# A change to a kernel

A Trainium2 kernel in raw Bass. Each change is traced through the code before it is run; then its result is given, and at the end why.

## The inputs

From the reference program:

~~~python
kernel_name = 'mk_prb_d1_jaxref_r4_e9b5a7'
_drawn_inputs = setup_inputs
def setup_inputs(seed: int=0):
    np.random.seed(seed)
    _w = jnp.asarray
    def _L0_attn_setup():
        import jax, jax.numpy as jnp
        import numpy as np
        D_MODEL = 256
        N_HEAD = 16
        SEQ = 512
        BATCH = 2
        key = jax.random.key(seed)
        x = jax.random.normal(key, (BATCH, SEQ, D_MODEL), dtype=jnp.float32)
        return {'x': x}
    _L0_attn_in = _L0_attn_setup()
    def _L0_ffn_setup():
        import jax, jax.numpy as jnp
        import numpy as np
        LORA_DIM = 16
        LORA_TOKEN_INDEX = 1
        B, S, D, H = (4, 512, 256, 1024)
        key = jax.random.key(seed)
        ks = jax.random.split(key, 6)
        x = jax.random.normal(ks[0], (B, S, D), dtype=jnp.float32)
        W1 = jax.random.normal(ks[1], (H, D), dtype=jnp.float32) * 0.02
        b1 = jnp.zeros((H,), dtype=jnp.float32)
        W2 = jax.random.normal(ks[2], (D, H), dtype=jnp.float32) * 0.02
        b2 = jnp.zeros((D,), dtype=jnp.float32)
        scale = jnp.asarray(0.001, dtype=jnp.float32)
        return {'x': x, 'W1': W1, 'b1': b1, 'W2': W2, 'b2': b2, 'scale': scale}
    _L0_ffn_in = _L0_ffn_setup()
    _d = {'L0_attn_x': _L0_attn_in['x'], 'L0_ffn_W1': _L0_ffn_in['W1'], 'L0_ffn_b1': _L0_ffn_in['b1'], 'L0_ffn_W2': _L0_ffn_in['W2'], 'L0_ffn_b2': _L0_ffn_in['b2'], 'L0_ffn_scale': _L0_ffn_in['scale']}
    _x0 = _d['L0_attn_x']
    _d['L0_attn_x'] = jax.random.normal(jax.random.fold_in(jax.random.key(seed), 1), (8, 1024, 256), dtype=_x0.dtype)
    del _x0
    return _d
def setup_inputs(seed=0):
    import zlib
    import numpy as np
    out = dict(_drawn_inputs(seed))
    spreads = {'L0_ffn_b1': (0.0, 0.313), 'L0_ffn_b2': (0.0, 0.1)}
    factors = {}
    for name, (base, spread) in spreads.items():
        noise = np.random.default_rng([zlib.crc32(name.encode()), seed]).standard_normal(out[name].shape)
        drawn = base * np.exp(spread * noise) if base else spread * noise
        out[name] = jnp.asarray(drawn.astype(out[name].dtype))
    for name, factor in factors.items():
        out[name] = (out[name] * factor).astype(out[name].dtype)
    return out
~~~

## The kernel

This version passes the check below. Parts that the changes do not touch are left out, as marked.

~~~python
from contextlib import ExitStack
import concourse.bass as bass
from concourse import mybir
FP32 = mybir.dt.float32
FP32R = mybir.dt.float32r
FP16 = mybir.dt.float16
I32 = mybir.dt.int32
ALU = mybir.AluOpType
ACT = mybir.ActivationFunctionType
B, S, D, HID = 8, 1024, 256, 1024
P = 128
HEADS, HD = 16, 16
NT = S // P
DT = D // P
MT = HID // P
BANK = 512
GH = 4
GROUPS = HEADS // GH
VW = 32
QSCALE = 1024.0
EXP_SCALE = HD ** -0.5 / QSCALE ** 2
EPS = 1e-5
CHUNK = 512
TB = CHUNK // P
NLORA = 4
HEAD_ROWS = 4 * HD
SLOTS = [
# ... lines 28 to 37 left out
NS = len(SLOTS)
HALF_DONE = (3, NS - 1)
SEQ = NS * GROUPS
ALL = B * SEQ
RING = 3
assert all(sum(n for _, _, n in segs) == BANK for segs in SLOTS)
assert sum(n for segs in SLOTS for _, _, n in segs) == sum(S - P * kb for kb in range(NT))
def columns(i):
    at = 0
    for kb, q0, n in SLOTS[i]:
        yield kb, q0, n, at, q0 == kb * P
        at += n
DIAG = [sum(c[4] for c in columns(i)) for i in range(NS)]
def masks_before(slot):
    return slot // NS * sum(DIAG) + sum(DIAG[:slot % NS])
PAIRS = SEQ // 2
BETWEEN = {
# ... lines 55 to 57 left out
BEHIND = {
# ... lines 59 to 71 left out
    13: [("ffn2", 1, 1, 12, 24, 0)],
    14: [("ffn2", 1, 2, 0, 8, 0)],
    15: [("ffn2", 1, 2, 8, 16, 0)],
    16: [("ffn2", 1, 2, 16, 24, 0)],
    17: [("ffn2", 1, 3, 0, 12, 0)],
}
FFN2_PASSES = 3 * MT
LN_STATS, LN_RSTD, LN_APPLY, ADD_B2 = 2, 3, (3, 4), (7, 9)
SCALE_ODD, ADD_M1, SPLIT_XT, SPLIT_M1, ADD_M2, COPY_V, SPLIT_M2 = 10, 10, 11, 12, 15, 16, 0
ADD_O = ((17, 0), (2, 1))
PIECES = 4
XT_USES = 4
def work_of(table, b, p):
    for what, *arg in table.get(p, ()):
        before = arg.pop() if what == "ffn2" else 0
        if what == "ffn2" and 0 <= b - before or what != "ffn2" and b < B and (what != "xn" or b + 1 < B):
            if b - before < B:
                yield what, b - before + (what == "xn"), *arg
def _uses():
    pieces = [("xn", 0, u) for u in range(XT_USES)]
# ... lines 92 to 95 left out
    bank, had, end = {}, [0, 0], {}
# ... lines 97 to 106 left out
USE = _uses()
assert len(USE) == XT_USES * B + B * (2 * MT + 2 * TB)
STACK_DMAS = 1 + GH // 2
STORE_DMAS = 3
def attention_ffn(nc, x, w1t, w2t, b1, b2, scale, out):
    ctx = ExitStack()
    with ctx:
        def sb(name, shape, dt=FP32):
            return ctx.enter_context(nc.sbuf_tensor(name, shape, dt))
        def pb(name, shape):
            return ctx.enter_context(nc.psum_tensor(name, shape, FP32))
        def sem(name):
            return ctx.enter_context(nc.semaphore(name))
        k_dram = nc.dram_tensor("k_dram", [B, HEADS, HD, 2, S], FP16, kind="Internal").ap()
        q_dram = nc.dram_tensor("q_dram", [B, HEADS, HD, 2, 2, S], FP16, kind="Internal").ap()
        o_dram = nc.dram_tensor("o_dram", [B, S, D], FP32, kind="Internal").ap()
        even_dram = nc.dram_tensor("even_dram", [B, 2 * NLORA, D], FP32, kind="Internal").ap()
        q_stack = sb("q_stack", [P, 2, 2, S], FP16)
        k_stack = sb("k_stack", [P, 2, 2, S], FP16)
        probs = sb("probs", [P, RING, GH, BANK])
        v_ones = sb("v_ones", [P, NT, HEADS, VW])
        xn = sb("xn", [P, NT, D])
# ... lines 129 to 132 left out
        xt_hi = sb("xt_hi", [P, DT, S], FP32R)
        xt_lo = sb("xt_lo", [P, DT, S], FP32R)
        xt_pair = sb("xt_pair", [P, 2, DT, S], FP16)
# ... lines 136 to 139 left out
        gelu = sb("gelu", [P, 2, CHUNK])
        g_hi = sb("g_hi", [P, MT, CHUNK], FP32R)
        g_lo = sb("g_lo", [P, MT, CHUNK], FP32R)
        even = sb("even", [P, 2 * NLORA, D])
        odd = sb("odd", [P, DT, 2 * NLORA])
        acc = sb("acc", [P, 2, NT, D])
        o_sb = sb("o_sb", [P, BANK])
        rden = sb("rden", [P, BANK // VW, 1])
        o_norm = sb("o_norm", [P, 2, BANK // VW, HD])
        o_tok = sb("o_tok", [P, TB, D])
        stats = sb("stats", [P, NT, 6])
        mean_var = sb("mean_var", [P, NT, 2])
        var_eps = sb("var_eps", [P, NT, 1])
        rstd = sb("rstd", [P, NT, 1])
        newton = sb("newton", [P, NT, 1])
        ident = sb("ident", [P, P])
        b1_sb = sb("b1_sb", [P, MT])
        b2_sb = sb("b2_sb", [P, D])
        scale_sb = sb("scale_sb", [P, 1])
        scores = pb("scores", [P, 2, 2 * BANK])
        o_ps = pb("o_ps", [P, 2, BANK])
        work = pb("work", [P, 2, BANK])
        consts_in, b1_in = sem("consts_in"), sem("b1_in")
        ident_zero, ident_made, v_ones_made = sem("ident_zero"), sem("ident_made"), sem("v_ones_made")
        x_in = [sem("x_in0"), sem("x_in1")]
        acc_in, w1_in, w2_in = sem("acc_in"), sem("w1_in"), sem("w2_in")
        stacks_in = [sem("stacks_in0"), sem("stacks_in1")]
        even_out, even_in, out_stored = sem("even_out"), sem("even_in"), sem("out_stored")
        group0_out, xn_half_ready = sem("group0_out"), sem("xn_half_ready")
        pair_out = [sem(f"pair_out{t}") for t in range(DT)]
        scores_ready, exp_done, masked, pv_done = sem("scores_ready"), sem("exp_done"), sem("masked"), sem("pv_done")
        o_evac = [sem("o_evac0"), sem("o_evac1")]
        o_normed, o_in = sem("o_normed"), sem("o_in")
        o_stored = [sem("o_stored0"), sem("o_stored1")]
        work_ready = sem("work_ready")
        work_free = [sem("work_free0"), sem("work_free1")]
        g_split, m2_added = sem("g_split"), sem("m2_added")
        w1_ready, w2_ready = sem("w1_ready"), sem("w2_ready")
        xn_ready, pair_ready, xt_split, v_ready = sem("xn_ready"), sem("pair_ready"), sem("xt_split"), sem("v_ready")
        acc_done = sem("acc_done")
        chain = sem("chain")
        block = ctx.enter_context(nc.Block())
        @block.sync
        def _(sp):
            def load_x(b):
                for half in range(2):
                    blocks = slice(NT // 2 * half, NT // 2 * (half + 1))
                    sp.dma_start(xn[:, blocks, :], x[b, :, :].rearrange("(t p) d -> p t d", p=P)[:, blocks, :])\
                      .then_inc(x_in[half], 16)
            def load_acc(b):
                sp.dma_start(acc[:, b % 2, :, :], x[b, :, :].rearrange("(t p) d -> p t d", p=P)).then_inc(acc_in, 16)
            def store_acc(b, half):
                blocks = slice(TB * half, TB * (half + 1))
                sp.wait_ge(acc_done, 2 * b + half + 1)
                sp.dma_start(out[b, :, :].rearrange("(t p) d -> p t d", p=P)[:, blocks, :], acc[:, b % 2, blocks, :])\
                  .then_inc(out_stored, 16)
            def load_w1():
                sp.dma_start(w1[:, :, :], w1t.rearrange("(t p) h -> p t h", p=P)).then_inc(w1_in, 16)
            def load_w2():
                sp.dma_start(w2, w2t.rearrange("(t p) o -> p t o", p=P)).then_inc(w2_in, 16)
            def store_even(b):
                sp.dma_start(even_dram[b, :, :], xn[1:1 + 4 * NLORA:2, 0, :]).then_inc(even_out, 16)
            def load_even(b):
                sp.wait_ge(even_out, 16 * b + 16)
                sp.dma_start(even[:, :, :], even_dram[b, :, :].partition_broadcast(P)).then_inc(even_in, 16)
            def store_heads(b, first, count, done):
                t, row = first * HD // P, first * HD % P
                heads, rows = slice(first, first + count), slice(row, row + count * HD)
                sp.dma_start(k_dram[b, heads, :, :, :].rearrange("h c a s -> (h c) a s"),
                             xt_pair[rows, :, t, :]).then_inc(done, 16)
                for part in range(2):
                    sp.dma_start(q_dram[b, heads, :, :, part, :].rearrange("h c a s -> (h c) a s"),
                                 xt_pair[rows, part, t, :].unsqueeze(1).broadcast_to([count * HD, 2, S]))\
                      .then_inc(done, 16)
            def load_stacks(b, g):
                sp.dma_start(q_stack[:, g % 2, :, :],
                             q_dram[b, GH * g:GH * (g + 1), :, :, :, :].rearrange("(u h) c a e s -> (h c a e) u s", h=2))\
                  .then_inc(stacks_in[g % 2], 16)
                for u in range(GH // 2):
                    first = GH * g + 2 * u
                    sp.dma_start(k_stack[:, g % 2, u, :],
                                 k_dram[b, first:first + 2, :, :, :].rearrange("h c a s -> (h c a) s").unsqueeze(1)
                                 .broadcast_to([HEAD_ROWS, 2, S])).then_inc(stacks_in[g % 2], 16)
            def store_o(b, g, half):
                sp.wait_ge(o_normed, 2 * (GROUPS * b + g) + half + 1)
                for j in range(GH):
                    col = HD * (GH * g + j)
                    sp.dma_start(o_dram[b, BANK * half:BANK * (half + 1), col:col + HD].rearrange("(a r) d -> r a d", r=VW),
                                 o_norm[VW * j:VW * (j + 1), half, :, :]).then_inc(o_stored[half], 16)
            def load_o(b, half):
                sp.wait_ge(o_stored[half], 16 * GH * GROUPS * (b + 1))
                if b or half:
                    sp.wait_ge(acc_done, 2 * b + half)
                sp.dma_start(o_tok[:, :, :], o_dram[b, BANK * half:BANK * (half + 1), :]
                             .rearrange("(t p) d -> p t d", p=P)).then_inc(o_in, 16)
            def scored(slots):
                sp.wait_ge(scores_ready, 2 * slots)
            load_x(0)
            sp.dma_start(scale_sb[:, :], scale.partition_broadcast(P)).then_inc(consts_in, 16)
            sp.dma_start(b2_sb[:, :], b2.partition_broadcast(P)).then_inc(consts_in, 16)
            sp.dma_start(b1_sb[:, :], b1).then_inc(b1_in, 16)
            load_w1()
            sp.wait_ge(xn_ready, 1)
            store_even(0)
            sp.wait_ge(pair_ready, 1)
            store_heads(0, 0, GH, group0_out)
            sp.wait_ge(group0_out, 16 * STORE_DMAS)
            load_stacks(0, 0)
            load_even(0)
            sp.wait_ge(xt_split, 1)
            load_w2()
            load_acc(0)
            store_heads(0, GH, GH, pair_out[0])
            for t in range(1, DT):
                sp.wait_ge(pair_ready, t + 1)
                store_heads(0, HEADS // DT * t, HEADS // DT, pair_out[t])
            for t in range(DT):
                sp.wait_ge(pair_out[t], 16 * STORE_DMAS)
            load_stacks(0, 1)
            for b in range(B):
                more = b + 1 < B
                if more:
                    sp.wait_ge(v_ready, GROUPS * (b + 1))
                    load_x(b + 1)
                    sp.wait_ge(w1_ready, b + 1)
# ... lines 265 to 273 left out
                if more:
                    if b:
                        sp.wait_ge(out_stored, 32 * b)
                    load_acc(b + 1)
                    sp.wait_ge(xn_ready, b + 2)
                    store_even(b + 1)
                    sp.wait_ge(m2_added, b + 1)
# ... lines 281 to 283 left out
                if more:
                    sp.wait_ge(pair_ready, DT * (b + 1) + 1)
                    store_heads(b + 1, 0, HEADS // DT, pair_out[0])
                scored(SEQ * b + 2 * NS)
                load_stacks(b, 3)
                store_o(b, 1, 1)
                if more:
                    sp.wait_ge(pair_ready, DT * (b + 1) + 2)
                    store_heads(b + 1, HEADS // DT, HEADS // DT, pair_out[1])
                store_o(b, 2, 0)
                if more:
                    sp.wait_ge(xt_split, b + 2)
                    load_w2()
                    for t in range(DT):
                        sp.wait_ge(pair_out[t], 16 * STORE_DMAS * (b + 2))
                    scored(SEQ * b + 3 * NS)
                    load_stacks(b + 1, 0)
# ... lines 301 to 309 left out
            store_acc(B - 1, 1)
            sp.wait_ge(out_stored, 32 * B)
        @block.gpsimd
        def _(pool):
            pool.memset(ident[:, :], 0.0).then_inc(ident_zero, 1)
            pool.memset(v_ones[:, :, :, HD:HD + 1], 1.0)
            pool.memset(v_ones[:, :, :, HD + 1:VW], 0.0).then_inc(v_ones_made, 1)
            pool.wait_ge(ident_zero, 1)
            pool.affine_select(out=ident[:, :], in_=ident[:, :], compare_op=ALU.not_equal, fill=1.0, base=0,
                               pattern=[[-1, P]], channel_multiplier=1).then_inc(ident_made, 1)
            for slot in range(ALL):
                if not DIAG[slot % NS]:
                    continue
                pool.wait_ge(exp_done, 2 * slot + 2)
                for _, _, _, at, diagonal in columns(slot % NS):
                    if diagonal:
                        blk = probs[:, slot % RING, :, at:at + P]
                        pool.affine_select(out=blk, in_=blk, compare_op=ALU.is_ge, fill=0.0, base=0,
                                           pattern=[[0, GH], [1, P]], channel_multiplier=-1).then_inc(masked, 1)
        @block.scalar
        def _(act):
            def exps(slot):
                for half in range(2):
                    act.wait_ge(scores_ready, 2 * slot + half + 1)
                    act.activation(probs[:, slot % RING, 2 * half:2 * half + 2, :].rearrange("p h q -> p (h q)"),
                                   scores[:, half, :], ACT.Exp, scale=EXP_SCALE).then_inc(exp_done, 1)
            def gelus(b, c):
                for m in range(MT):
                    bank, _, end = USE["ffn1", b, c, m]
                    done = MT * (2 * b + c) + m
                    act.wait_ge(work_ready, end + 1)
                    if done >= 2:
                        act.wait_ge(g_split, done - 1)
                    act.activation(gelu[:, m % 2, :], work[:, bank, :], ACT.Gelu,
                                   bias=b1_sb[:, m:m + 1]).then_inc(work_free[bank], 1)
            exps(0)
            exps(1)
            act.wait_ge(b1_in, 16)
            for b in range(B):
                for p in range(PAIRS):
                    slot = SEQ * b + 2 * p
                    for ahead in (slot + 2, slot + 3):
                        if ahead < ALL:
                            exps(ahead)
                    for what, of, *arg in work_of(BEHIND, b, p):
                        if what == "ffn1":
                            gelus(of, *arg)
        @block.tensor
        def _(pe):
            def bank_for(*piece):
                bank, had, _ = USE[piece]
                if had:
                    pe.wait_ge(work_free[bank], had)
                return bank
            def scores_of(slot):
                b, g, i = slot // SEQ, slot // NS % GROUPS, slot % NS
                if i == 0:
                    pe.wait_ge(stacks_in[g % 2], 16 * STACK_DMAS * (2 * b + g // 2 + 1))
                for half in range(2):
                    if 2 * slot + half >= 2:
                        pe.wait_ge(exp_done, 2 * slot + half - 1)
                    for kb, q0, n, at, _ in columns(i):
                        for h in range(2):
                            rows = slice(HEAD_ROWS * h, HEAD_ROWS * (h + 1))
                            last = pe.matmul(scores[:, half, h * BANK + at:h * BANK + at + n],
                                             k_stack[rows, g % 2, half, kb * P:(kb + 1) * P],
                                             q_stack[rows, g % 2, half, q0:q0 + n], start=at == 0, stop=True,
                                             skip_group_check=True)
                    last.then_inc(scores_ready, 1)
            def times_v(slot):
                b, g, i = slot // SEQ, slot // NS % GROUPS, slot % NS
                if i == 0:
                    pe.wait_ge(v_ready, GROUPS * b + g + 1)
                pe.wait_ge(exp_done, 2 * slot + 2)
                masks = masks_before(slot)
                for kb, q0, n, at, diagonal in columns(i):
                    half = q0 // BANK
                    if diagonal:
                        masks += 1
                        pe.wait_ge(masked, masks)
                    if kb == 0 and slot >= NS:
                        pe.wait_ge(o_evac[half], GROUPS * b + g)
                    for j in range(GH):
                        last = pe.matmul(o_ps[VW * j:VW * (j + 1), half, q0 % BANK:q0 % BANK + n],
                                         v_ones[:, kb, GH * g + j, :], probs[:, slot % RING, j, at:at + n],
                                         start=kb == 0, stop=True, skip_group_check=True)
                last.then_inc(pv_done, 1)
            def ffn1(b, c):
                tok = slice(CHUNK * c, CHUNK * (c + 1))
                if c == 0:
                    pe.wait_ge(w1_ready, b + 1)
                    pe.wait_ge(xt_split, b + 1)
                for m in range(MT):
                    hid = slice(P * m, P * (m + 1))
                    bank = bank_for("ffn1", b, c, m)
                    passes = [(w, xx, t) for t in range(DT) for w, xx in ((w1_hi, xt_hi), (w1_hi, xt_lo), (w1_lo, xt_hi))]
                    for n, (w, xx, t) in enumerate(passes):
                        last = pe.matmul(work[:, bank, :], w[:, t, hid], xx[:, t, tok],
                                         start=n == 0, stop=n == len(passes) - 1)
                    last.then_inc(work_ready, 1)
            def ffn2(b, c, tb, first, until):
                if first == 0 and tb == 0:
                    pe.wait_ge(w2_ready, b + 1)
                    pe.wait_ge(g_split, MT * (2 * b + c + 1))
                bank = bank_for("ffn2", b, c, tb) if first == 0 else USE["ffn2", b, c, tb][0]
                tok = slice(P * tb, P * (tb + 1))
                passes = [(gg, w, m) for m in range(MT) for gg, w in ((g_hi, w2_hi), (g_hi, w2_lo), (g_lo, w2_hi))]
                for n in range(first, until):
                    gg, w, m = passes[n]
                    last = pe.matmul(work[:, bank, 0:D], gg[:, m, tok], w[:, m, :],
                                     start=n == 0, stop=n == FFN2_PASSES - 1)
                if until == FFN2_PASSES:
                    last.then_inc(work_ready, 1)
            def transpose_xn(b, u):
                if b == 0 and u == 0:
                    pe.wait_ge(xn_half_ready, 1)
                else:
                    pe.wait_ge(xn_ready, b + 1)
                bank = bank_for("xn", b, u)
                for t in range(BANK // P):
                    last = pe.transpose(work[:, bank, P * t:P * (t + 1)],
                                        xn[:, 4 * (u % 2) + t, P * (u // 2):P * (u // 2 + 1)], ident[:, :])
                last.then_inc(work_ready, 1)
            pe.wait_ge(ident_made, 1)
            for u in range(XT_USES):
                transpose_xn(0, u)
            scores_of(0)
            scores_of(1)
            for b in range(B + 1):
                for p in range(PAIRS if b < B else 1):
                    slot = SEQ * b + 2 * p
                    if slot + 2 < ALL:
                        scores_of(slot + 2)
                    if slot < ALL:
                        times_v(slot)
# ... lines 445 to 457 left out
        def _(dve):
            links = [0]
            def link(ins):
                links[0] += 1
                ins.then_inc(chain, 1)
                dve.wait_ge(chain, links[0])
            def ln_stats(b):
                for t in range(NT):
                    if t % (NT // 2) == 0:
                        dve.wait_ge(x_in[t // (NT // 2)], 16 * b + 16)
                    ins = dve.bn_stats(stats[:, t, :], xn[:, t, :])
                link(ins)
                for t in range(NT):
                    ins = dve.bn_aggr(mean_var[:, t, :], stats[:, t, :])
                link(ins)
            def ln_rstd():
                link(dve.tensor_scalar(var_eps[:, :, :], mean_var[:, :, 1:2], EPS, None, ALU.add))
                link(dve.tensor_scalar(newton[:, :, :].bitcast(I32), var_eps[:, :, :].bitcast(I32), 1, None,
                                       ALU.logical_shift_right))
                link(dve.tensor_scalar(rstd[:, :, :].bitcast(I32), newton[:, :, :].bitcast(I32), -1.0,
                                       float(0x5F3759DF), ALU.mult, ALU.add))
                for _ in range(3):
                    link(dve.scalar_tensor_tensor(newton[:, :, :], rstd[:, :, :], -0.5, rstd[:, :, :], ALU.mult, ALU.mult))
                    link(dve.tensor_tensor(newton[:, :, :], newton[:, :, :], var_eps[:, :, :], ALU.mult))
                    link(dve.scalar_tensor_tensor(rstd[:, :, :], newton[:, :, :], 1.5, rstd[:, :, :], ALU.add, ALU.mult))
            def ln_apply(half, done):
                for t in range(NT // 2 * half, NT // 2 * (half + 1)):
                    ins = dve.tensor_scalar(xn[:, t, :], xn[:, t, :], mean_var[:, t, 0:1], rstd[:, t, :],
                                            ALU.subtract, ALU.mult)
                if done is not None:
                    ins.then_inc(done, 1)
            def evac_xt(b, u):
                bank, _, end = USE["xn", b, u]
                dve.wait_ge(work_ready, end + 1)
                dve.tensor_copy(xt[:, u // 2, BANK * (u % 2):BANK * (u % 2 + 1)], work[:, bank, :])\
                   .then_inc(work_free[bank], 1)
            def evacuated(*piece):
                bank, had, _ = USE[piece]
                dve.wait_ge(work_free[bank], had + 1)
            def split_pair(b, t):
                evacuated("xn", b, 2 * t)
                evacuated("xn", b, 2 * t + 1)
                dve.wait_ge(pair_out[t], 16 * STORE_DMAS * b)
                link(dve.tensor_scalar(xt_pair[:, 0, t, :], xt[:, t, :], QSCALE, None, ALU.mult))
                dve.scalar_tensor_tensor(xt_pair[:, 1, t, :], xt[:, t, :], QSCALE, xt_pair[:, 0, t, :],
                                         ALU.mult, ALU.subtract).then_inc(pair_ready, 1)
            def split(hi, lo, full, done):
                link(dve.tensor_copy(hi, full))
                dve.tensor_tensor(lo, full, hi.bitcast(FP32), ALU.subtract).then_inc(done, 1)
            def scale_odd():
                rows = xt[:, :, 2:2 + 4 * NLORA:2]
                link(dve.tensor_scalar(odd[:, :, :], rows, scale_sb[:, 0:1], None, ALU.mult))
# ... lines 510 to 518 left out
            def split_xt():
                split_pieces(xt_hi[:, :, :].rearrange("p t s -> p (t s)"), xt_lo[:, :, :].rearrange("p t s -> p (t s)"),
                             xt_w2[:, :], xt_split)
            def copy_v(g):
                dve.tensor_copy(v_ones[:, :, GH * g:GH * (g + 1), 0:HD],
                                xn[:, :, GH * HD * g:GH * HD * (g + 1)].rearrange("p t (h d) -> p t h d", h=GH))\
                   .then_inc(v_ready, 1)
            def add_m1(b):
                dve.wait_ge(w1_in, 16 * b + 16)
                dve.wait_ge(even_in, 16 * b + 16)
                for t in range(DT):
                    for i in range(NLORA):
                        part = w1[:, t, D * i:D * (i + 1)]
                        ins = dve.scalar_tensor_tensor(part, even[:, i, :], odd[:, t, i:i + 1], part, ALU.mult, ALU.add)
                link(ins)
            def split_m1():
                split_pieces(w1_hi[:, :, :].rearrange("p t h -> p (t h)"), w1_lo[:, :, :].rearrange("p t h -> p (t h)"),
                             w1[:, :, :].rearrange("p t h -> p (t h)"), w1_ready)
            def add_m2(b):
                dve.wait_ge(w2_in, 16 * b + 16)
                step = HID // D
                cols = D // NLORA
                w2_v = w2.rearrange("p (c t) o -> p c t o", t=DT)
                for t in range(DT):
                    for i in range(NLORA):
                        part = w2_v[:, :, t, cols * i:cols * (i + 1)]
                        ins = dve.scalar_tensor_tensor(
                            part, even[:, NLORA + i, :].rearrange("p (a c) -> p c a", c=step),
                            odd[:, t, NLORA + i:NLORA + i + 1], part, ALU.mult, ALU.add)
                ins.then_inc(m2_added, 1)
                dve.wait_ge(m2_added, b + 1)
            def split_m2():
                split_pieces(w2_hi[:, :, :].rearrange("p t o -> p (t o)"), w2_lo[:, :, :].rearrange("p t o -> p (t o)"),
                             xt_w2[:, :], w2_ready)
            def add_b2(b, half):
                dve.wait_ge(acc_in, 16 * b + 16)
                part = acc[:, b % 2, TB * half:TB * (half + 1), :]
                link(dve.tensor_tensor(part, part, b2_sb[:, :].unsqueeze(1).broadcast_to([P, TB, D]), ALU.add))
            def evac_o(slot):
                half = HALF_DONE.index(slot % NS)
                dve.wait_ge(pv_done, slot + 1)
                ins = dve.transpose(o_sb[:, :], o_ps[:, half, :])
                ins.then_inc(o_evac[half], 1)
                dve.wait_ge(o_evac[half], slot // NS + 1)
                o_t = o_sb[:, :].rearrange("p (a c) -> p a c", c=VW)
                link(dve.reciprocal(rden[:, :, :], o_t[:, :, HD:HD + 1]))
                dve.wait_ge(o_stored[half], 16 * GH * (slot // NS))
                dve.tensor_tensor(o_norm[:, half, :, :], o_t[:, :, 0:HD],
                                  rden[:, :, :].broadcast_to([P, BANK // VW, HD]), ALU.mult).then_inc(o_normed, 1)
                dve.wait_ge(o_normed, 2 * (slot // NS) + half + 1)
            def add_o(b, half):
                dve.wait_ge(o_in, 16 * (2 * b + half + 1))
                part = acc[:, b % 2, TB * half:TB * (half + 1), :]
                dve.tensor_tensor(part, part, o_tok[:, :, :], ALU.add).then_inc(acc_done, 1)
            def add_ffn(b, c, tb):
                bank, _, end = USE["ffn2", b, c, tb]
                dve.wait_ge(work_ready, end + 1)
                part = acc[:, b % 2, TB * c + tb, :]
                dve.tensor_tensor(part, part, work[:, bank, 0:D], ALU.add).then_inc(work_free[bank], 1)
                evacuated("ffn2", b, c, tb)
            def split_gelu(b, c):
                for m in range(MT):
                    evacuated("ffn1", b, c, m)
                    split(g_hi[:, m, :], g_lo[:, m, :], gelu[:, m % 2, :], g_split)
            dve.wait_ge(v_ones_made, 1)
            ln_stats(0)
            ln_rstd()
            ln_apply(0, xn_half_ready)
            ln_apply(1, xn_ready)
            for t in range(DT):
                for half in range(2):
                    dve.wait_ge(work_ready, 2 * t + half + 1)
                    tok = slice(BANK * half, BANK * (half + 1))
                    link(dve.tensor_scalar(xt_pair[:, 0, t, tok], work[:, half, :], QSCALE, None, ALU.mult))
                    ins = dve.scalar_tensor_tensor(xt_pair[:, 1, t, tok], work[:, half, :], QSCALE,
                                                   xt_pair[:, 0, t, tok], ALU.mult, ALU.subtract)
                ins.then_inc(pair_ready, 1)
                for half in range(2):
                    evac_xt(0, 2 * t + half)
            dve.wait_ge(xn_ready, 1)
            for g in range(GROUPS):
                copy_v(g)
            dve.wait_ge(consts_in, 32)
            for u in range(XT_USES):
                evacuated("xn", 0, u)
            scale_odd()
            split_xt()
            add_m1(0)
            split_m1()
            add_m2(0)
            split_m2()
            for b in range(B + 1):
                more = b + 1 < B
                for p in range(PAIRS if b < B else 1):
                    slot = SEQ * b + 2 * p
                    for s in (slot, slot + 1):
                        if s < ALL and s % NS in HALF_DONE:
                            evac_o(s)
                    if b == 0 and p == 2:
                        add_b2(0, 0)
                        add_b2(0, 1)
                    for what, of, *arg in work_of(BEHIND, b, p):
                        if what == "ffn1":
                            split_gelu(of, *arg)
                        elif what == "ffn2" and arg[3] == FFN2_PASSES:
                            add_ffn(of, *arg[:2])
                        elif what == "xn":
# ... lines 626 to 628 left out
                    for half in range(2):
                        at, later = ADD_O[half]
                        if p == at and 0 <= b - later < B:
                            add_o(b - later, half)
                    if p == SPLIT_M2 and 0 < b < B:
                        split_m2()
                    if more:
                        if p == LN_STATS:
                            ln_stats(b + 1)
                        if p == LN_RSTD:
                            ln_rstd()
                        if p == LN_APPLY[0]:
                            ln_apply(0, None)
                        if p == LN_APPLY[1]:
                            ln_apply(1, xn_ready)
                        if p in ADD_B2:
                            add_b2(b + 1, ADD_B2.index(p))
                        if p == SCALE_ODD:
                            scale_odd()
                        if p == SPLIT_XT:
                            split_xt()
                        if p == COPY_V:
                            for g in range(GROUPS - 1):
                                copy_v(g)
                        if p == ADD_M1:
                            add_m1(b + 1)
                        if p == SPLIT_M1:
                            split_m1()
                        if p == PAIRS - 1:
                            copy_v(GROUPS - 1)
                        if p == ADD_M2:
                            add_m2(b + 1)
            add_o(B - 1, 1)
def kernel(**inputs):
    import numpy as np
    import concourse.bacc as bacc
    from concourse.bass_utils import run_bass_kernel_spmd
    nc = bacc.Bacc("TRN2", target_bir_lowering=False, num_devices=1)
    arrays = {
        "x": np.ascontiguousarray(inputs["L0_attn_x"]),
        "w1t": np.ascontiguousarray(np.transpose(inputs["L0_ffn_W1"])),
        "w2t": np.ascontiguousarray(np.transpose(inputs["L0_ffn_W2"])),
        "b1": np.ascontiguousarray(np.transpose(np.reshape(inputs["L0_ffn_b1"], (MT, P)))),
        "b2": np.reshape(inputs["L0_ffn_b2"], (D,)),
        "scale": np.reshape(inputs["L0_ffn_scale"], (1,)),
    }
    args = [nc.dram_tensor(n, a.shape, mybir.dt.from_np(a.dtype), kind="ExternalInput").ap() for n, a in arrays.items()]
    args.append(nc.dram_tensor("out", (B, S, D), FP32, kind="ExternalOutput").ap())
    attention_ffn(nc, *args)
    r = run_bass_kernel_spmd(nc, [arrays], core_ids=[0])
    return r.results[0]["out"]
~~~

## The check

Each version is built for the chip and then run in the instruction-level simulator with its race detector on. The run must end, and the outputs must be finite and agree with the reference within bounds. A version can fail by a data race, a semaphore race, a deadlock, NaN or inf, wrong values, a read of memory that it has not written, or a refusal by the build. The simulator fills memory that was never written with NaN and refuses most reads of bytes that still belong to an earlier tile. The race detector takes semaphore waits and drains, with what follows from them, as order. Queue order serves between TensorE's matmuls and transposes, except in the row-tile case below; on another engine it does not order a compute instruction's write after an earlier compute instruction's read, whatever the distance. It also counts as data races, when nothing orders them, two engines on one PSUM bank and 32-partition quadrant, reads included; two matmuls from different row tiles of one tiling mode into one bank and quadrant; and two Pool instructions in which different Q7 cores both read or both write the same 16 partitions, the cores being counted from each operand's start partition. A wait on an engine's compute instruction covers its earlier compute instructions. Most reads of SBUF or PSUM bytes last written under another tensor's name are refused, padding included.

## Change 1, to the kernel above

~~~diff
--- before.py
+++ after.py
@@ -75,13 +75,36 @@
     16: [("ffn2", 1, 2, 16, 24, 0)],
     17: [("ffn2", 1, 3, 0, 12, 0)],
 }
+FIRST_BETWEEN = {
+    12: [("ffn2", 1, 0, 0, 12, 0)],
+}
+FIRST_BEHIND = {
+    4: [("ffn1", 0)],
+    6: [("ffn2", 0, 0, 0, 24, 0)],
+    7: [("ffn2", 0, 1, 0, 24, 0)],
+    8: [("ffn2", 0, 2, 0, 12, 0), ("xn", 0)],
+    9: [("ffn2", 0, 2, 12, 24, 0), ("xn", 1)],
+    10: [("ffn2", 0, 3, 0, 24, 0), ("xn", 2)],
+    11: [("xn", 3), ("ffn1", 1)],
+    12: [("ffn2", 1, 0, 12, 24, 0)],
+    13: [("ffn2", 1, 1, 0, 12, 0)],
+    14: [("ffn2", 1, 1, 12, 24, 0)],
+    15: [("ffn2", 1, 2, 0, 12, 0)],
+    16: [("ffn2", 1, 2, 12, 24, 0)],
+    17: [("ffn2", 1, 3, 0, 12, 0)],
+}
 FFN2_PASSES = 3 * MT
 LN_STATS, LN_RSTD, LN_APPLY, ADD_B2 = 2, 3, (3, 4), (7, 9)
 SCALE_ODD, ADD_M1, SPLIT_XT, SPLIT_M1, ADD_M2, COPY_V, SPLIT_M2 = 10, 10, 11, 12, 15, 16, 0
+FIRST_LN_STATS, FIRST_LN_RSTD, FIRST_LN_APPLY, FIRST_ADD_B2 = 5, 6, (6, 7), (8, 9)
+FIRST_SCALE_ODD, FIRST_ADD_M1, FIRST_SPLIT_XT, FIRST_SPLIT_M1, FIRST_ADD_M2, FIRST_COPY_V = 11, 11, 12, 13, 16, 15
+BOOT_XT, BOOT_ADD_M1, BOOT_SPLIT_M1, BOOT_ADD_M2, BOOT_SPLIT_M2 = 0, 1, 2, 3, 4
 ADD_O = ((17, 0), (2, 1))
 PIECES = 4
 XT_USES = 4
 def work_of(table, b, p):
+    if b == 0:
+        table = FIRST_BETWEEN if table is BETWEEN else FIRST_BEHIND
     for what, *arg in table.get(p, ()):
         before = arg.pop() if what == "ffn2" else 0
         if what == "ffn2" and 0 <= b - before or what != "ffn2" and b < B and (what != "xn" or b + 1 < B):
@@ -144,6 +167,7 @@
         odd = sb("odd", [P, DT, 2 * NLORA])
         acc = sb("acc", [P, 2, NT, D])
         o_sb = sb("o_sb", [P, BANK])
+        high = o_sb[:, :].bitcast(FP16).rearrange("p (w s) -> p w s", w=2)
         rden = sb("rden", [P, BANK // VW, 1])
         o_norm = sb("o_norm", [P, 2, BANK // VW, HD])
         o_tok = sb("o_tok", [P, TB, D])
@@ -153,6 +177,7 @@
         rstd = sb("rstd", [P, NT, 1])
         newton = sb("newton", [P, NT, 1])
         ident = sb("ident", [P, P])
+        low_rows = sb("low_rows", [P, 2])
         b1_sb = sb("b1_sb", [P, MT])
         b2_sb = sb("b2_sb", [P, D])
         scale_sb = sb("scale_sb", [P, 1])
@@ -160,12 +185,14 @@
         o_ps = pb("o_ps", [P, 2, BANK])
         work = pb("work", [P, 2, BANK])
         consts_in, b1_in = sem("consts_in"), sem("b1_in")
-        ident_zero, ident_made, v_ones_made = sem("ident_zero"), sem("ident_made"), sem("v_ones_made")
+        ident_zero, ident_made = sem("ident_zero"), sem("ident_made")
         x_in = [sem("x_in0"), sem("x_in1")]
         acc_in, w1_in, w2_in = sem("acc_in"), sem("w1_in"), sem("w2_in")
         stacks_in = [sem("stacks_in0"), sem("stacks_in1")]
         even_out, even_in, out_stored = sem("even_out"), sem("even_in"), sem("out_stored")
-        group0_out, xn_half_ready = sem("group0_out"), sem("xn_half_ready")
+        xn_half_ready, rstd_ready, low_rows_made = sem("xn_half_ready"), sem("rstd_ready"), sem("low_rows_made")
+        repeated = [sem("repeated0"), sem("repeated1")]
+        spread, high_made, boot_stacked = sem("spread"), sem("high_made"), sem("boot_stacked")
         pair_out = [sem(f"pair_out{t}") for t in range(DT)]
         scores_ready, exp_done, masked, pv_done = sem("scores_ready"), sem("exp_done"), sem("masked"), sem("pv_done")
         o_evac = [sem("o_evac0"), sem("o_evac1")]
@@ -178,6 +205,12 @@
         xn_ready, pair_ready, xt_split, v_ready = sem("xn_ready"), sem("pair_ready"), sem("xt_split"), sem("v_ready")
         acc_done = sem("acc_done")
         chain = sem("chain")
+        def dims_repeated(u, half):
+            dims = xn[:, TB * half:TB * (half + 1), 2 * HD * u:2 * HD * (u + 1)]
+            return (gelu[:, u, :].rearrange("p (t c r) -> p t c r", t=TB, r=4),
+                    dims.unsqueeze(3).broadcast_to([P, TB, 2 * HD, 4]))
+        def spread_bank(u, half):
+            return o_ps[:, u, :] if half else work[:, u, :]
         block = ctx.enter_context(nc.Block())
         @block.sync
         def _(sp):
@@ -235,24 +268,19 @@
             def scored(slots):
                 sp.wait_ge(scores_ready, 2 * slots)
             load_x(0)
+            load_w1()
             sp.dma_start(scale_sb[:, :], scale.partition_broadcast(P)).then_inc(consts_in, 16)
             sp.dma_start(b2_sb[:, :], b2.partition_broadcast(P)).then_inc(consts_in, 16)
             sp.dma_start(b1_sb[:, :], b1).then_inc(b1_in, 16)
-            load_w1()
-            sp.wait_ge(xn_ready, 1)
-            store_even(0)
-            sp.wait_ge(pair_ready, 1)
-            store_heads(0, 0, GH, group0_out)
-            sp.wait_ge(group0_out, 16 * STORE_DMAS)
-            load_stacks(0, 0)
-            load_even(0)
-            sp.wait_ge(xt_split, 1)
             load_w2()
             load_acc(0)
-            store_heads(0, GH, GH, pair_out[0])
-            for t in range(1, DT):
+            sp.wait_ge(xn_half_ready, 1)
+            store_even(0)
+            load_even(0)
+            for t in range(DT):
                 sp.wait_ge(pair_ready, t + 1)
-                store_heads(0, HEADS // DT * t, HEADS // DT, pair_out[t])
+                first = max(GH, HEADS // DT * t)
+                store_heads(0, first, HEADS // DT * (t + 1) - first, pair_out[t])
             for t in range(DT):
                 sp.wait_ge(pair_out[t], 16 * STORE_DMAS)
             load_stacks(0, 1)
@@ -313,10 +341,25 @@
         def _(pool):
             pool.memset(ident[:, :], 0.0).then_inc(ident_zero, 1)
             pool.memset(v_ones[:, :, :, HD:HD + 1], 1.0)
-            pool.memset(v_ones[:, :, :, HD + 1:VW], 0.0).then_inc(v_ones_made, 1)
+            pool.memset(v_ones[:, :, :, HD + 1:VW], 0.0)
             pool.wait_ge(ident_zero, 1)
             pool.affine_select(out=ident[:, :], in_=ident[:, :], compare_op=ALU.not_equal, fill=1.0, base=0,
                                pattern=[[-1, P]], channel_multiplier=1).then_inc(ident_made, 1)
+            pool.wait_ge(rstd_ready, 1)
+            for t in range(NT // 2, NT):
+                ins = pool.tensor_scalar(xn[:, t, :], xn[:, t, :], mean_var[:, t, 0:1], rstd[:, t, :],
+                                         ALU.subtract, ALU.mult)
+            ins.then_inc(xn_ready, 1)
+            pool.wait_ge(xn_ready, 1)
+            for u in range(GH // 2):
+                pool.wait_ge(spread, u + 1)
+                to, dims = dims_repeated(u, 1)
+                pool.tensor_copy(to, dims).then_inc(repeated[1], 1)
+            pool.wait_ge(xn_half_ready, 1)
+            for g in range(GROUPS):
+                pool.tensor_copy(v_ones[:, :, GH * g:GH * (g + 1), 0:HD],
+                                 xn[:, :, GH * HD * g:GH * HD * (g + 1)].rearrange("p t (h d) -> p t h d", h=GH))\
+                    .then_inc(v_ready, 1)
             for slot in range(ALL):
                 if not DIAG[slot % NS]:
                     continue
@@ -342,7 +385,23 @@
                         act.wait_ge(g_split, done - 1)
                     act.activation(gelu[:, m % 2, :], work[:, bank, :], ACT.Gelu,
                                    bias=b1_sb[:, m:m + 1]).then_inc(work_free[bank], 1)
+            def high_parts(half):
+                for u in range(GH // 2):
+                    k = GH // 2 * half + u
+                    act.wait_ge(spread, k + 1)
+                    for which in range(2):
+                        if k:
+                            act.wait_ge(boot_stacked, 2 * k + which - 1)
+                        act.activation(high[:, which, :], spread_bank(u, half), ACT.Identity,
+                                       scale=low_rows[:, which:which + 1]).then_inc(high_made, 1)
+            act.wait_ge(xn_half_ready, 1)
+            for u in range(GH // 2):
+                to, dims = dims_repeated(u, 0)
+                act.activation(to, dims, ACT.Identity).then_inc(repeated[0], 1)
+            act.wait_ge(low_rows_made, 2)
+            high_parts(0)
             exps(0)
+            high_parts(1)
             exps(1)
             act.wait_ge(b1_in, 16)
             for b in range(B):
@@ -363,9 +422,11 @@
                 return bank
             def scores_of(slot):
                 b, g, i = slot // SEQ, slot // NS % GROUPS, slot % NS
-                if i == 0:
-                    pe.wait_ge(stacks_in[g % 2], 16 * STACK_DMAS * (2 * b + g // 2 + 1))
+                if i == 0 and slot:
+                    pe.wait_ge(stacks_in[g % 2], 16 * STACK_DMAS * (2 * b + g // 2 + g % 2))
                 for half in range(2):
+                    if slot < NS:
+                        pe.wait_ge(boot_stacked, 2 * (half + 1) if slot < 2 else 2 * (GH // 2 + half + 1))
                     if 2 * slot + half >= 2:
                         pe.wait_ge(exp_done, 2 * slot + half - 1)
                     for kb, q0, n, at, _ in columns(i):
@@ -387,8 +448,11 @@
                     if diagonal:
                         masks += 1
                         pe.wait_ge(masked, masks)
-                    if kb == 0 and slot >= NS:
-                        pe.wait_ge(o_evac[half], GROUPS * b + g)
+                    if kb == 0:
+                        if slot >= NS:
+                            pe.wait_ge(o_evac[half], GROUPS * b + g)
+                        else:
+                            pe.wait_ge(boot_stacked, 4 * (GH // 2))
                     for j in range(GH):
                         last = pe.matmul(o_ps[VW * j:VW * (j + 1), half, q0 % BANK:q0 % BANK + n],
                                          v_ones[:, kb, GH * g + j, :], probs[:, slot % RING, j, at:at + n],
@@ -421,20 +485,30 @@
                 if until == FFN2_PASSES:
                     last.then_inc(work_ready, 1)
             def transpose_xn(b, u):
-                if b == 0 and u == 0:
-                    pe.wait_ge(xn_half_ready, 1)
-                else:
-                    pe.wait_ge(xn_ready, b + 1)
+                if b == 0 and u < 2:
+                    pe.wait_ge(boot_stacked, 2 * (u + 1))
+                pe.wait_ge(xn_ready, b + 1)
                 bank = bank_for("xn", b, u)
                 for t in range(BANK // P):
                     last = pe.transpose(work[:, bank, P * t:P * (t + 1)],
                                         xn[:, 4 * (u % 2) + t, P * (u // 2):P * (u // 2 + 1)], ident[:, :])
                 last.then_inc(work_ready, 1)
+            def spread_rows(u, half):
+                pe.wait_ge(repeated[half], u + 1)
+                for t in range(TB):
+                    last = pe.transpose(spread_bank(u, half)[:, P * t:P * (t + 1)], gelu[:, u, P * t:P * (t + 1)],
+                                        ident[:, :])
+                last.then_inc(spread, 1)
             pe.wait_ge(ident_made, 1)
-            for u in range(XT_USES):
+            for half in range(2):
+                for u in range(GH // 2):
+                    spread_rows(u, half)
+            scores_of(0)
+            for u in range(2):
                 transpose_xn(0, u)
-            scores_of(0)
             scores_of(1)
+            for u in range(2, XT_USES):
+                transpose_xn(0, u)
             for b in range(B + 1):
                 for p in range(PAIRS if b < B else 1):
                     slot = SEQ * b + 2 * p
@@ -580,33 +654,52 @@
                 for m in range(MT):
                     evacuated("ffn1", b, c, m)
                     split(g_hi[:, m, :], g_lo[:, m, :], gelu[:, m % 2, :], g_split)
-            dve.wait_ge(v_ones_made, 1)
+            def boot_rows():
+                dve.wait_ge(ident_made, 1)
+                by_row = ident[:, :].rearrange("p (c a e) -> p e a c", a=2, e=2)
+                for which, rows in ((0, by_row[:, 1, :, :]), (1, ident[:, :].rearrange("p (c a e) -> p a e c", a=2, e=2)[:, 1, :, :])):
+                    link(dve.tensor_reduce(low_rows[:, which:which + 1], rows, mybir.AxisListType.XY, ALU.add))
+                for which in range(2):
+                    dve.tensor_scalar(low_rows[:, which:which + 1], low_rows[:, which:which + 1], QSCALE, None, ALU.mult)\
+                       .then_inc(low_rows_made, 1)
+            def boot_stacks(half):
+                for u in range(GH // 2):
+                    k = GH // 2 * half + u
+                    for which, stack in enumerate((q_stack, k_stack)):
+                        dve.wait_ge(high_made, 2 * k + which + 1)
+                        dve.scalar_tensor_tensor(stack[:, 0, u, BANK * half:BANK * (half + 1)], spread_bank(u, half),
+                                                 QSCALE, high[:, which, :], ALU.mult, ALU.subtract).then_inc(boot_stacked, 1)
+            def boot_pair(u):
+                t, tok = u // 2, slice(BANK * (u % 2), BANK * (u % 2 + 1))
+                _, _, end = USE["xn", 0, u]
+                dve.wait_ge(work_ready, end + 1)
+                link(dve.tensor_scalar(xt_pair[:, 0, t, tok], work[:, u % 2, :], QSCALE, None, ALU.mult))
+                ins = dve.scalar_tensor_tensor(xt_pair[:, 1, t, tok], work[:, u % 2, :], QSCALE,
+                                               xt_pair[:, 0, t, tok], ALU.mult, ALU.subtract)
+                if u % 2:
+                    ins.then_inc(pair_ready, 1)
+            def boot_xt(u):
+                t, tok = u // 2, slice(BANK * (u % 2), BANK * (u % 2 + 1))
+                if u % 2 == 0:
+                    link(dve.tensor_scalar(odd[:, t, :], work[:, 0, 2:2 + 4 * NLORA:2], scale_sb[:, 0:1], None, ALU.mult))
+                link(dve.tensor_copy(xt_hi[:, t, tok], work[:, u % 2, :]))
+                ins = dve.tensor_tensor(xt_lo[:, t, tok], work[:, u % 2, :], xt_hi[:, t, tok].bitcast(FP32), ALU.subtract)
+                ins.then_inc(work_free[u % 2], 1)
+                evacuated("xn", 0, u)
+            boot_rows()
             ln_stats(0)
             ln_rstd()
+            dve.sem_inc(rstd_ready, 1)
             ln_apply(0, xn_half_ready)
-            ln_apply(1, xn_ready)
-            for t in range(DT):
-                for half in range(2):
-                    dve.wait_ge(work_ready, 2 * t + half + 1)
-                    tok = slice(BANK * half, BANK * (half + 1))
-                    link(dve.tensor_scalar(xt_pair[:, 0, t, tok], work[:, half, :], QSCALE, None, ALU.mult))
-                    ins = dve.scalar_tensor_tensor(xt_pair[:, 1, t, tok], work[:, half, :], QSCALE,
-                                                   xt_pair[:, 0, t, tok], ALU.mult, ALU.subtract)
-                ins.then_inc(pair_ready, 1)
-                for half in range(2):
-                    evac_xt(0, 2 * t + half)
-            dve.wait_ge(xn_ready, 1)
-            for g in range(GROUPS):
-                copy_v(g)
+            boot_stacks(0)
+            boot_pair(0)
+            boot_stacks(1)
+            boot_pair(1)
             dve.wait_ge(consts_in, 32)
-            for u in range(XT_USES):
-                evacuated("xn", 0, u)
-            scale_odd()
-            split_xt()
-            add_m1(0)
-            split_m1()
-            add_m2(0)
-            split_m2()
+            for u in range(2):
+                boot_xt(u)
+            for u in range(2, XT_USES):
+                boot_pair(u)
             for b in range(B + 1):
                 more = b + 1 < B
                 for p in range(PAIRS if b < B else 1):
@@ -614,9 +707,6 @@
                     for s in (slot, slot + 1):
                         if s < ALL and s % NS in HALF_DONE:
                             evac_o(s)
-                    if b == 0 and p == 2:
-                        add_b2(0, 0)
-                        add_b2(0, 1)
                     for what, of, *arg in work_of(BEHIND, b, p):
                         if what == "ffn1":
                             split_gelu(of, *arg)
@@ -632,31 +722,45 @@
                             add_o(b - later, half)
                     if p == SPLIT_M2 and 0 < b < B:
                         split_m2()
+                    if b == 0:
+                        if p == BOOT_XT:
+                            for u in range(2, XT_USES):
+                                boot_xt(u)
+                            dve.sem_inc(xt_split, 1)
+                            add_b2(0, 0)
+                            add_b2(0, 1)
+                        if p == BOOT_ADD_M1:
+                            add_m1(0)
+                        if p == BOOT_SPLIT_M1:
+                            split_m1()
+                        if p == BOOT_ADD_M2:
+                            add_m2(0)
+                        if p == BOOT_SPLIT_M2:
+                            split_m2()
                     if more:
-                        if p == LN_STATS:
+                        if p == (LN_STATS if b else FIRST_LN_STATS):
                             ln_stats(b + 1)
-                        if p == LN_RSTD:
+                        if p == (LN_RSTD if b else FIRST_LN_RSTD):
                             ln_rstd()
-                        if p == LN_APPLY[0]:
-                            ln_apply(0, None)
-                        if p == LN_APPLY[1]:
-                            ln_apply(1, xn_ready)
-                        if p in ADD_B2:
-                            add_b2(b + 1, ADD_B2.index(p))
-                        if p == SCALE_ODD:
+                        for half in range(2):
+                            if p == (LN_APPLY if b else FIRST_LN_APPLY)[half]:
+                                ln_apply(half, xn_ready if half else None)
+                            if p == (ADD_B2 if b else FIRST_ADD_B2)[half]:
+                                add_b2(b + 1, half)
+                        if p == (SCALE_ODD if b else FIRST_SCALE_ODD):
                             scale_odd()
-                        if p == SPLIT_XT:
+                        if p == (SPLIT_XT if b else FIRST_SPLIT_XT):
                             split_xt()
-                        if p == COPY_V:
+                        if p == (COPY_V if b else FIRST_COPY_V):
                             for g in range(GROUPS - 1):
                                 copy_v(g)
-                        if p == ADD_M1:
+                        if p == (ADD_M1 if b else FIRST_ADD_M1):
                             add_m1(b + 1)
-                        if p == SPLIT_M1:
+                        if p == (SPLIT_M1 if b else FIRST_SPLIT_M1):
                             split_m1()
                         if p == PAIRS - 1:
                             copy_v(GROUPS - 1)
-                        if p == ADD_M2:
+                        if p == (ADD_M2 if b else FIRST_ADD_M2):
                             add_m2(b + 1)
             add_o(B - 1, 1)
 def kernel(**inputs):
~~~

### Trace

1. The hunks, in order.
   - Tables: `FIRST_BETWEEN`, `FIRST_BEHIND`, `FIRST_*` and `BOOT_*` reschedule batch 0; `work_of` swaps tables at b == 0.
   - Memory: `high` is an FP16 view of `o_sb`, and `low_rows` [128, 2] is new.
   - Semaphores: `v_ones_made` and `group0_out` go. `rstd_ready`, `low_rows_made`, `repeated`, `spread`, `high_made` and `boot_stacked` come.
   - Helpers: `dims_repeated` (gelu, xn) and `spread_bank` (work for half 0, o_ps for half 1).
   - sync: reordered first loads; stack 0 no longer goes through DRAM; `store_heads` starts at head 4.
   - Pool: normalises xn half 1, repeats dims for half 1, copies V for batch 0.
   - Act: repeats dims for half 0, adds `high_parts`.
   - PE: new waits, `spread_rows`, interleaved transposes.
   - DVE: `boot_rows`, `boot_stacks`, `boot_pair`, `boot_xt`, moved boot work.

2. Constants. The block sum is 8192 - 128*28 = 4608, so NS = 4608/512 = 9, SEQ = 36, PAIRS = 18, and HALF_DONE = (3, 8). `SLOTS` and `_uses` are partly left out and their contents are not guessed.

3. Row layout of the built stack. `dims_repeated` repeats 32 dims 4 times, so transposed row = c*4 + r with r = 2a + e. The DRAM path gives q part e and k part a. `by_row[:, 1]` selects e = 1 for column 0 (`q_stack`), and the second view selects a = 1 for column 1 (`k_stack`). Times QSCALE, `high` is fp16(1024x) on low rows and 0 elsewhere; `1024x - high` gives the low part or the high part. The layouts agree.

4. `low_rows` order. Both reduces are linked, the scaling increments `low_rows_made` to 2, and Act waits for 2. `boot_rows` waits `ident_made`. All ordered.

5. Pool normalising. Is rstd complete when `dve.sem_inc(rstd_ready, 1)` fires? `ln_rstd` ends in `link`, whose wait on `chain` precedes the increment, so it is not a bare sequencer increment beside running work. Pool increments `xn_ready` and waits for it before copying. DVE's next `xn_ready` increment follows `x_in` at 32, which follows sync's `v_ready` wait for 4, itself after Pool. One source per value.

6. Removed `v_ones_made` and `xn_ready` waits. V copies and the memsets are now Pool's, and `v_ready` covers earlier Pool instructions. Could `load_x(1)` overwrite xn while PE still transposes it? Sync first waits `pair_ready` 1 and 2; the second follows `boot_pair(3)`, which waits the fourth transpose's `work_ready`. That closes it.

7. Stack counts. `STACK_DMAS` is 3, so 48 per load. With load (0, 0) gone, even side: g = 2 waits 48*(0+1+0) = 48, and b = 1, g = 0 waits 48*2 = 96. Odd side: g = 1 waits 48*(0+0+1) = 48, g = 3 waits 96. These match.

8. Deadlock at boot. PE issues spread (0,0), (1,0), (0,1), (1,1). Pool waits `spread` 1 and 2 before filling gelu for half 1, both already supplied. Act does `high_parts(0)`, `exps(0)`, `high_parts(1)`, `exps(1)`. `scores_of(0)` needs `boot_stacked` 2 then 4, from `boot_stacks(0)`. `boot_pair(0)` needs the transpose issued after `scores_of(0)`; `boot_pair(1)` likewise. Transpose u = 2 needs bank 0 free, given by `boot_xt(0)`. No cycle appears.

9. Reuse of `high`. Act at (k, which) waits `boot_stacked` 2k + which - 1 for k > 0, exactly the DVE read of (k-1, which). For k = 0 nothing was there. `evac_o` writes `o_sb` only after `pv_done` 4, and `times_v` waited `boot_stacked` 8. The SBUF side is ordered.

10. The PSUM side of the same pair. Act runs
   `act.activation(high[:, which, :], spread_bank(u, half), ...)` for which = 0, 1, and DVE reads `spread_bank(u, half)` again in `scalar_tensor_tensor`. Both read one bank over all 128 partitions. Is Act's which = 1 read ordered with DVE's which = 0 read?
   - k = 0 (half 0, u = 0, bank work[0]): Act's which = 0 raises `high_made` to 1. Because of `if k:`, which = 1 has no `boot_stacked` wait and starts next, reading work[0].
   - DVE which = 0 waits `high_made` >= 2*0 + 0 + 1 = 1, then also reads work[0]. It does not wait for 2.
   - So Act's second read and DVE's first read are released by the same event, with nothing between them.
   - k = 1 (work[1]): Act which = 1 waits `boot_stacked` 2, which DVE reached at k = 0; DVE which = 0 waits `high_made` 3. Again unordered.
   - k = 3 (o_ps[1]): Act waits 6, DVE waits 7; DVE's own increment to 7 is not awaited by Act's which = 1. Unordered.
   The check counts two engines on one bank and quadrant as a race, reads included, and the Trainium skill's PSUM page states that a ScalarE read with a VectorE read on one bank and quadrant raises `PSUM_COLLISION`. Different output columns of `high` are no help.

11. Does any other wait close it? Act's `spread` wait concerns PE only. DVE's wait for `high_made` 2k + 2 comes after its which = 0 instruction has been issued. Queue order is per engine. Nothing closes step 10.

12. Other banks. `transpose_xn(0, 0)` waits `boot_stacked` 2 and u = 1 waits 4; DVE's which = 1 wait covers Act's reads too. o_ps is protected by `boot_stacked` 8 on kb 0. `boot_pair` and `boot_xt` leave DVE alone on the work banks until their next users.

13. Rescheduled V copy. At p = 15, `evac_o(30)` waits `pv_done` 31, so groups 0 to 2 (slots 0 to 26) are read before `copy_v` rewrites them; group 3 waits for slot 35 at p = 17. Sound.

14. Weighing. The one fault is the unordered pair of PSUM reads, first at k = 0 and repeated for all four k; it is met early in the boot, before any output. Act's next read is released without a wait as DVE starts, so overlap is expected on an ordinary schedule. The expected failure is a data race through a bank conflict. What remains uncertain is builder behaviour and the lines left out.

Verdict before the run: it fails with a data race (chance of passing: 6 in 100).

### Result

The version failed with a data race.

~~~text
PsumBankConflict: PSUM bank conflict (core 0): DVE READ(work) and the earlier Activation READ(work) both use PSUM bank 6, partitions 0-31, and nothing orders them: the earlier instruction is Activation instruction #4 and engine DVE is only synchronized with Activation instructions through #3.
Prior Instruction I-1212 : ACT Activation out=[dt.float16@o_sb_set+512:[[1024, 128], [1, 512]]] in=[dt.float32@work_set:[[1024, 128], [1, 512]], 0, dt.float32@low_rows_set+1:[[2, 128], [1, 1]], 0] func=ActivationFunctionType.Identity  update:S[high_made]++1
Current Instruction I-9916 : DVE TensorScalarPtr wait:S[high_made]>=1 out=[dt.float16@q_stack_set:[[4096, 128], [1, 512]]] in=[dt.float32@work_set:[[1024, 128], [1, 512]], 1024, dt.float16@o_sb_set:[[1024, 128], [1, 512]]] op0=AluOpType.mult reverse0=False op1=AluOpType.subtract reverse1=False apply_transpose=False is_tensor_scalar_addr=False is_scalar_tensor_tensor=True is_tensor_tensor_scan=False negate_second_output=False  update:S[boot_stacked]++1
~~~

## Trying a fix

Step 10 found this at k = 0: Activation #4 is the which = 1 read of work (bank 6), while DVE's `high_made` >= 1 covers only through #3. DVE must wait for both Act reads, count 2k + 2; one wait mends all four k.

~~~diff
--- before.py
+++ after.py
@@ -666,6 +666,6 @@
                 for u in range(GH // 2):
                     k = GH // 2 * half + u
+                    dve.wait_ge(high_made, 2 * k + 2)
                     for which, stack in enumerate((q_stack, k_stack)):
-                        dve.wait_ge(high_made, 2 * k + which + 1)
                         dve.scalar_tensor_tensor(stack[:, 0, u, BANK * half:BANK * (half + 1)], spread_bank(u, half),
                                                  QSCALE, high[:, which, :], ALU.mult, ALU.subtract).then_inc(boot_stacked, 1)
~~~

DVE now reads a bank only after both Act reads of it. Act's two instructions for k need at most `boot_stacked` 2k, which DVE supplies while handling k - 1, so no cycle forms. For the next k, Act reads another bank, and its `boot_stacked` waits still guard `high`. The remaining risk is a fault hidden behind this one, above all in the rescheduled first batch, whose sync lines are partly left out. Chance of passing: 80 in 100.

The patched version passed the check.

The run confirms that waiting for both Act reads cures the conflict, and shows no second fault behind it; the patched version was not run on a chip. Given up is the overlap of DVE's which = 0 combine with Act's which = 1 read of that bank. Act may still read the next bank during DVE's which = 1 combine. DVE's wait for both reads is one way to order the pair, not the only one. Untried: with DVE's old waits kept, Act's which = 1 read could wait for `boot_stacked` 2k + 1 instead; together with the patch's wait, that one would deadlock.

## Why change 1 failed

The deciding rule, that two engines on one bank and quadrant conflict, reads included, is the check's, and the Trainium skill's PSUM page states the same. Before the change, DVE alone read the work banks during the boot, and Act's first reads were of `scores`.

On a chip, the PSUM page says such overlapping reads raise `PSUM_COLLISION` and mostly return wrong data. Harm is therefore likely if they overlap (not run).

The trace in hindsight. The cause was reached. Step 10 decided it, and its waits at k = 0, 1 and 3 hold.

One phrase in step 10 is false: "released by the same event". At k = 0 Act's which = 1 read has no semaphore wait on DVE, and DVE alone waits for the which = 0 read.

Step 8 leans on left-out lines of `_uses` for bank numbers. The failing run settled the bank conflict and stopped there. The patched version keeps the ordering that steps 5, 6 and 13 close, and passed.

To carry over. When a change has two engines access one PSUM bank and quadrant, reads included, check that each access by one is ordered with each access by the other, by a wait on either side. A wait for the instruction whose result is consumed does not cover a later read of the same bank.
